# A change to a kernel

A Trainium2 kernel in raw Bass for eight cores. Each change is traced through the code before it is run; then its result is given, and at the end why.

## The inputs

From the reference program:

~~~python
kernel_name = 'mk_recurrent_d1_jaxref_r8_26de62'
~~~

The reference program's inputs, by name, type and shape, before any split over the cores:

~~~text
L0_attn_hidden_states: float32 [2, 1024, 512]
L0_attn_up_w: float32 [128, 512]
L0_attn_gate_w: float32 [128, 512]
L0_attn_local_point: float32 [128]
L0_attn_local_approx_output: float32 [512, 128]
L0_attn_fuse_weight: float32 [512, 128, 6]
L0_attn_discount_factor: float32 [6]
L0_attn_ffn_gate_w: float32 [1248, 512]
L0_attn_ffn_up_w: float32 [1248, 512]
L0_attn_ffn_down_w: float32 [512, 1248]
L0_ffn_gate_t: int32 [1792, 512]
L0_ffn_up_t: int32 [1792, 512]
L0_ffn_down_t: int32 [512, 1792]
L0_ffn_gate_s: float32 [1792]
L0_ffn_up_s: float32 [1792]
L0_ffn_down_s: float32 [512]
~~~

## The kernel

This version passes the check below.

~~~python
import math
from contextlib import ExitStack
import concourse.bass as bass
from concourse import mybir
P = 128
F32 = mybir.dt.float32
F32R = mybir.dt.float32r
F16 = mybir.dt.float16
I32 = mybir.dt.int32
ALU = mybir.AluOpType
ACT = mybir.ActivationFunctionType
CORES = 8
ALL_ROWS = 2048
ROWS = ALL_ROWS // CORES
RT = ROWS // P
H = 512
KT = H // P
S = 128
G = 6
FA, FB = 1792, 1248
JA = FA // P
JB = (FB + P - 1) // P
CW = KT * P
CHUNK = 3 * CW
GATE, UP, DOWN = PARTS = tuple(slice(i * CW, (i + 1) * CW) for i in range(3))
ORDER = "BBBABAABAABAABABAABAAAAB"
UNITS = len(ORDER)
NTH = [ORDER[:u].count(ORDER[u]) for u in range(UNITS)]
UNIT_A = [u for u in range(UNITS) if ORDER[u] == "A"]
UNIT_B = [u for u in range(UNITS) if ORDER[u] == "B"]
assert len(UNIT_A) == JA and len(UNIT_B) == JB
RAW = 6
INTS = 4
WD = 4
WB = 4
HB = 3
WARM = 23
SPLIT = 3
assert ORDER[:SPLIT] == "B" * SPLIT
TERM_AFTER = {u: n // 2 for n, u in enumerate(UNIT_A) if n % 2 == 0}
FUSE_AFTER = {u: n // 2 for n, u in enumerate(UNIT_A) if n % 2 == 1}
PROJECTION, DISTANCE = slice(0, CW), slice(CW, 2 * CW)
PROJECTION_HALVES = (slice(0, CW // 2), slice(CW // 2, CW))
DISTANCE_HALVES = (slice(CW, CW + CW // 2), slice(CW + CW // 2, 2 * CW))
LOCAL_PARTS = DISTANCE_HALVES + (PROJECTION,)
XS = 2.0 ** 11
HALF = H // 2
EPS = 1e-5
KEEP = 2.5
RESULTS = ((0, slice(0, H)), (1, slice(0, HALF)), (1, slice(HALF, H)))
WIDE = 4
GSC, USC, LP, DISC = 0, JA, 2 * JA, 2 * JA + 1
VEC = 2 * JA + 1 + G
def build(nc, x, wA, wB, wlocal, wfuse, vec, dscale, out):
    with ExitStack() as ctx:
        def sb(name, shape, dt):
            return ctx.enter_context(nc.sbuf_tensor(name, shape, dt))
        def psum(name):
            return ctx.enter_context(nc.psum_tensor(name, [P, 512], F32))
        def sem(name):
            return ctx.enter_context(nc.semaphore(name))
        xrow = sb("xrow", [P, RT, H], F32)
        xn = sb("xn", [P, RT, H], F32)
        res = xn
        xhi = sb("xhi", [P, KT, ROWS], F32R)
        xlo = sb("xlo", [P, KT, ROWS], F32R)
        xhi16 = sb("xhi16", [P, KT, ROWS], F16)
        xlo16 = sb("xlo16", [P, KT, ROWS], F16)
        bn = sb("bn", [P, RT, 6], F32)
        mv = sb("mv", [P, RT, 2], F32)
        negm = sb("negm", [P, 1], F32)
        rstd = sb("rstd", [P, RT], F32)
        eps = sb("eps", [P, 1], F32)
        unused = sb("unused", [P, 2], F32)
        ident = sb("ident", [P, P], F32)
        idle = sb("idle", [P, ROWS], F16)
        raw = sb("raw", [P, RAW, CHUNK], F32)
        wint = sb("wint", [P, INTS, 2 * CW], F16)
        wdown = sb("wdown", [P, WD, CW], F32R)
        whi = sb("whi", [P, WB, CHUNK], F32R)
        wlo = sb("wlo", [P, WB, CHUNK], F32R)
        lraw = sb("lraw", [P, 2 * CW], F32)
        lhi = sb("lhi", [P, 2 * CW], F32R)
        llo = sb("llo", [P, 2 * CW], F32R)
        fraw = sb("fraw", [P, G + 1, H], F32)
        fuse_flat = fraw[:, :, :].rearrange("p m h -> p (m h)")
        fhi = sb("fhi", [P, G + 1, H], F32R)
        flo = sb("flo", [P, G + 1, H], F32R)
        vecs = sb("vecs", [P, VEC], F32)
        em = sb("em", [P, G], F32)
        euler = sb("euler", [P, G], F32)
        minus = sb("minus", [P, G], F32)
        dsb = sb("dsb", [P, H], F32)
        sg = sb("sg", [P, 2, ROWS], F32)
        h32 = sb("h32", [P, 2, ROWS], F32)
        hhi = sb("hhi", [P, HB, ROWS], F32R)
        hlo = sb("hlo", [P, HB, ROWS], F32R)
        up = sb("up", [P, 2, ROWS], F32)
        delta = sb("delta", [P, ROWS], F32)
        near = sb("near", [P, ROWS], F32)
        thi = sb("thi", [P, G + 1, ROWS], F32R)
        tlo = sb("tlo", [P, G + 1, ROWS], F32R)
        g = lraw[:, :].rearrange("p (i h) -> p i h", i=RT)
        late = sb("late", [P, H], F32)
        pair = [(psum(f"gate{i}"), psum(f"up{i}")) for i in range(2)]
        turned = ctx.enter_context(nc.psum_tensor("turned", [P, KT, 512], F32))
        acc_a = [turned[:, i, :] for i in range(RT)]
        acc_b = [turned[:, RT + i, :] for i in range(RT)]
        last_banks = [bank[:, 0:HALF] for bank in pair[1]]
        s_x = [sem(f"s_x{i}") for i in range(RT)]
        s_vec = sem("s_vec")
        s_ds = sem("s_ds")
        s_local = [sem(f"s_local{i}") for i in range(3)]
        s_fuse = [sem(f"s_fuse{n}") for n in range(G // 2 + 1)]
        s_part = [[sem(f"s_part{u}_{p}") for p in range(3)] for u in range(SPLIT)]
        s_raw = [sem(f"s_raw{i}") for i in range(RAW)]
        s_out = [sem(f"s_out{i}") for i in range(RT + 1)]
        s_eps = sem("s_eps")
        s_idle = sem("s_idle")
        s_xhi16 = sem("s_xhi16")
        s_xlo16 = sem("s_xlo16")
        s_scales = sem("s_scales")
        s_zero = sem("s_zero")
        s_id = sem("s_id")
        s_bn = sem("s_bn")
        s_ag = sem("s_ag")
        s_sd = sem("s_sd")
        s_neg = sem("s_neg")
        s_rs = sem("s_rs")
        s_xn_pool = sem("s_xn_pool")
        s_xn_dve = sem("s_xn_dve")
        s_T = sem("s_T")
        s_xhi_act = sem("s_xhi_act")
        s_xhi_dve = sem("s_xhi_dve")
        s_xlo = sem("s_xlo")
        s_dhi = sem("s_dhi")
        s_dlo = sem("s_dlo")
        s_phi = sem("s_phi")
        s_plo = sem("s_plo")
        s_em = sem("s_em")
        s_pow = sem("s_pow")
        s_fhi = sem("s_fhi")
        s_flo = sem("s_flo")
        s_int = sem("s_int")
        s_wdown = sem("s_wdown")
        s_whi = [sem(f"s_whi{p}") for p in range(3)]
        s_wlo = [sem(f"s_wlo{p}") for p in range(3)]
        s_gate = sem("s_gate")
        s_up = sem("s_up")
        s_silu = sem("s_silu")
        s_free = sem("s_free")
        s_hhi = sem("s_hhi")
        s_hlo = sem("s_hlo")
        s_down = sem("s_down")
        s_dve = sem("s_dve")
        s_term = sem("s_term")
        s_ascaled = sem("s_ascaled")
        s_g = sem("s_g")
        s_s = sem("s_s")
        s_res = sem("s_res")
        block = ctx.enter_context(nc.Block())
        def banks(u):
            return pair[(u + 1) % 2]
        def landed(u, part):
            if u < SPLIT:
                return s_part[u][part], 16
            return s_raw[u % RAW], 16 * (u // RAW + (u % RAW >= SPLIT))
        def both(n):
            return slice(2 * n, 2 * n + 2)
        @block.sync
        def _(sp):
            def source(u):
                n = NTH[u]
                return (wA if ORDER[u] == "A" else wB)[:, n * CHUNK:(n + 1) * CHUNK]
            def target(u):
                to = raw[:, u % RAW, :]
                return to.bitcast(I32) if ORDER[u] == "A" else to
            for i in range(RT):
                sp.dma_start(xrow[:, i, :], x[i * P:(i + 1) * P, :]).then_inc(s_x[i], 16)
            for n, part in enumerate(LOCAL_PARTS):
                sp.dma_start(lraw[:, part], wlocal[:, part]).then_inc(s_local[n], 16)
            def third(u, p):
                sp.dma_start(target(u)[:, PARTS[p]], source(u)[:, PARTS[p]]).then_inc(s_part[u][p], 16)
            sp.wait_ge(s_x[0], 16)
            third(0, 0)
            third(0, 1)
            sp.dma_start(vecs[:, :], vec).then_inc(s_vec, 16)
            for u in (1, 2):
                third(u, 0)
                third(u, 1)
            third(0, 2)
            sp.dma_start(target(SPLIT), source(SPLIT)).then_inc(s_raw[SPLIT % RAW], 16)
            third(1, 2)
            third(2, 2)
            for u in range(SPLIT + 1, UNITS):
                before = u - RAW
                if before >= 0:
                    if ORDER[before] == "A":
                        sp.wait_ge(s_int, NTH[before] + 1)
                        sp.wait_ge(s_wdown, NTH[before] + 1)
                    else:
                        for p in range(3):
                            sp.wait_ge(s_wlo[p], NTH[before] + 1)
                sp.dma_start(target(u), source(u)).then_inc(s_raw[u % RAW], 16)
                if u in FUSE_AFTER and FUSE_AFTER[u] % 2 == 0:
                    m = FUSE_AFTER[u]
                    pieces = slice(m * H, min(m + 2, G + 1) * H)
                    sp.dma_start(fuse_flat[:, pieces], wfuse[:, pieces]).then_inc(s_fuse[m // 2], 16)
            sp.dma_start(dsb[:, :], dscale).then_inc(s_ds, 16)
            for n, (i, cols) in enumerate(RESULTS):
                sp.wait_ge(s_res, n + 1)
                sp.dma_start(out[i * P:(i + 1) * P, cols], res[:, i, cols]).then_inc(s_out[n], 16)
            for n in range(len(RESULTS)):
                sp.wait_ge(s_out[n], 16)
        @block.gpsimd
        def _(pool):
            pool.memset(ident[:, :], 0.0).then_inc(s_zero, 1)
            pool.wait_ge(s_zero, 1)
            pool.affine_select(out=ident[:, :], in_=ident[:, :], compare_op=ALU.not_equal, fill=1.0, base=0,
                               pattern=[[-1, P]], channel_multiplier=1).then_inc(s_id, 1)
            pool.memset(euler[:, :], math.e).then_inc(s_pow, 1)
            pool.wait_ge(s_neg, 1)
            pool.wait_ge(s_rs, 1)
            pool.tensor_scalar(xn[:, 0, 0:HALF], xrow[:, 0, 0:HALF], negm[:, 0:1], rstd[:, 0:1], ALU.add, ALU.mult)\
                .then_inc(s_xn_pool, 1)
            for n, part in enumerate(DISTANCE_HALVES):
                pool.wait_ge(s_local[n], 16)
                pool.tensor_scalar(lhi[:, part], lraw[:, part], 1.0, 1.0, ALU.mult, ALU.mult).then_inc(s_dhi, 1)
            for n, part in enumerate(DISTANCE_HALVES):
                pool.wait_ge(s_dhi, n + 1)
                pool.tensor_tensor(llo[:, part], lraw[:, part], lhi[:, part].bitcast(F32), ALU.subtract).then_inc(s_dlo, 1)
            pool.wait_ge(s_vec, 16)
            pool.tensor_scalar(minus[:, :], vecs[:, DISC:DISC + G], -1.0, 1.0, ALU.mult, ALU.mult).then_inc(s_pow, 1)
            pool.wait_ge(s_pow, 2)
            pool.tensor_tensor(minus[:, 1:G], minus[:, 1:G], vecs[:, DISC:DISC + G - 1], ALU.add).then_inc(s_pow, 1)
            pool.wait_ge(s_pow, 3)
            pool.tensor_tensor(em[:, :], euler[:, :], minus[:, :], ALU.pow).then_inc(s_em, 1)
        @block.scalar
        def _(act):
            def integers_down(u):
                a = NTH[u]
                act.wait_ge(*landed(u, 2))
                if a >= WD:
                    act.wait_ge(s_down, UNIT_A[a - WD] + 1)
                act.activation(wdown[:, a % WD, :], raw[:, u % RAW, DOWN].bitcast(I32), ACT.Copy).then_inc(s_wdown, 1)
            def weights_high(u, p):
                b = NTH[u]
                act.wait_ge(*landed(u, p))
                if b >= WB and p == 0:
                    act.wait_ge(s_down, UNIT_B[b - WB] + 1)
                act.activation(whi[:, b % WB, PARTS[p]], raw[:, u % RAW, PARTS[p]], ACT.Copy).then_inc(s_whi[p], 1)
            def fuse_high(m):
                act.wait_ge(s_fuse[m // 2], 16)
                act.activation(fhi[:, m, :], fraw[:, m, :], ACT.Copy).then_inc(s_fhi, 1)
            act.wait_ge(s_eps, 1)
            act.activation(unused[:, 0:1], eps[:, :], ACT.Sqrt)
            for i in range(RT):
                act.wait_ge(s_ag, i + 1)
                act.activation(rstd[:, i:i + 1], mv[:, i, 1:2], ACT.Sqrt, bias=eps[:, 0:1]).then_inc(s_sd, 1)
                if i == 0:
                    act.activation(negm[:, :], mv[:, 0, 0:1], ACT.Copy, scale=-1.0).then_inc(s_neg, 1)
            act.activation(unused[:, 1:2], eps[:, :], ACT.Silu)
            for k in (1, 3):
                act.wait_ge(s_T, k + 1)
                act.activation(xhi[:, k, :], turned[:, k, 0:ROWS], ACT.Copy).then_inc(s_xhi_act, 1)
            act.wait_ge(s_local[2], 16)
            for part in PROJECTION_HALVES:
                act.activation(lhi[:, part], lraw[:, part], ACT.Copy).then_inc(s_phi, 1)
            weights_high(0, 0)
            weights_high(0, 1)
            for n in range(2):
                act.wait_ge(s_xlo, n + 1)
                act.activation(xhi16[:, both(n), :], turned[:, both(n), 0:ROWS], ACT.Copy, scale=XS).then_inc(s_xhi16, 1)
            weights_high(1, 0)
            weights_high(1, 1)
            for u in range(UNITS):
                coming = ORDER[u + 2] if u + 2 < UNITS else None
                if u == UNIT_A[0]:
                    act.wait_ge(s_scales, 2)
                act.wait_ge(s_gate, u + 2)
                act.activation(sg[:, u % 2, :], banks(u)[0][:, 0:ROWS], ACT.Silu,
                               scale=vecs[:, GSC + NTH[u]:GSC + NTH[u] + 1] if ORDER[u] == "A" else 1.0).then_inc(s_silu, 1)
                if coming == "B":
                    weights_high(u + 2, 0)
                act.wait_ge(s_free, u + 2)
                if u >= HB:
                    act.wait_ge(s_down, u - HB + 1)
                act.activation(hhi[:, u % HB, :], h32[:, u % 2, :], ACT.Copy).then_inc(s_hhi, 1)
                if coming == "A":
                    integers_down(u + 2)
                if coming == "B":
                    weights_high(u + 2, 1)
                if u < SPLIT:
                    weights_high(u, 2)
                if coming == "B" and u + 2 >= SPLIT:
                    weights_high(u + 2, 2)
                if u in FUSE_AFTER:
                    fuse_high(FUSE_AFTER[u])
            for i in range(RT):
                act.wait_ge(s_ascaled, i + 1)
                act.activation(g[:, i, :], g[:, i, :], ACT.Silu).then_inc(s_g, 1)
        @block.vector
        def _(dve):
            steps = [0]
            def link(ins):
                steps[0] += 1
                ins.then_inc(s_dve, 1)
                dve.wait_ge(s_dve, steps[0])
            def stats(i):
                dve.wait_ge(s_x[i], 16)
                dve.bn_stats(bn[:, i, :], xrow[:, i, :]).then_inc(s_bn, 1)
            def aggregate(i):
                dve.wait_ge(s_bn, i + 1)
                dve.bn_aggr(mv[:, i, :], bn[:, i, :]).then_inc(s_ag, 1)
            def inverse(i):
                dve.wait_ge(s_sd, i + 1)
                dve.reciprocal(rstd[:, i:i + 1], rstd[:, i:i + 1]).then_inc(s_rs, 1)
            def normalised(i, cols):
                dve.tensor_scalar(xn[:, i, cols], xrow[:, i, cols], mv[:, i, 0:1], rstd[:, i:i + 1], ALU.subtract, ALU.mult)\
                    .then_inc(s_xn_dve, 1)
            def projection_low():
                dve.wait_ge(s_phi, 2)
                dve.tensor_tensor(llo[:, PROJECTION], lraw[:, PROJECTION], lhi[:, PROJECTION].bitcast(F32), ALU.subtract)\
                    .then_inc(s_plo, 1)
            def weights_low(u, p):
                b, part = NTH[u], PARTS[p]
                if b >= WB and p == 0:
                    dve.wait_ge(s_down, UNIT_B[b - WB] + 1)
                dve.wait_ge(s_whi[p], b + 1)
                dve.tensor_tensor(wlo[:, b % WB, part], raw[:, u % RAW, part], whi[:, b % WB, part].bitcast(F32),
                                  ALU.subtract).then_inc(s_wlo[p], 1)
            def integers(u):
                a = NTH[u]
                dve.wait_ge(*landed(u, 1))
                if a >= INTS:
                    dve.wait_ge(s_up, UNIT_A[a - INTS] + 2)
                dve.tensor_scalar(wint[:, a % INTS, :], raw[:, u % RAW, 0:2 * CW].bitcast(I32), 1.0, None, ALU.mult)\
                    .then_inc(s_int, 1)
            def fuse_low(m):
                dve.wait_ge(s_fhi, m + 1)
                dve.tensor_tensor(flo[:, m, :], fraw[:, m, :], fhi[:, m, :].bitcast(F32), ALU.subtract).then_inc(s_flo, 1)
            def local_out():
                distance, projection = banks(-1)
                dve.wait_ge(s_vec, 16)
                dve.wait_ge(s_gate, 1)
                dve.tensor_scalar(delta[:, :], distance[:, 0:ROWS], vecs[:, LP:LP + 1], None, ALU.subtract).then_inc(s_dve, 1)
                dve.wait_ge(s_up, 1)
                dve.tensor_scalar(up[:, 0, :], projection[:, 0:ROWS], 1.0, None, ALU.mult).then_inc(s_free, 1)
                steps[0] += 1
                dve.wait_ge(s_dve, steps[0])
                dve.wait_ge(s_free, 1)
            def nearby():
                link(dve.scalar_tensor_tensor(out=near[:, :], in0=delta[:, :], scalar=KEEP, in1=delta[:, :],
                                              op0=ALU.is_le, op1=ALU.mult))
                link(dve.scalar_tensor_tensor(out=near[:, :], in0=delta[:, :], scalar=-KEEP, in1=near[:, :],
                                              op0=ALU.is_ge, op1=ALU.mult))
            def term(m):
                old, new = up[:, (m + 1) % 2, :], up[:, m % 2, :]
                if m:
                    if m == 1:
                        dve.wait_ge(s_em, 1)
                    link(dve.scalar_tensor_tensor(out=new, in0=old, scalar=em[:, m - 1:m], in1=(near if m == 5 else delta)[:, :],
                                                  op0=ALU.mult, op1=ALU.mult))
                link(dve.tensor_scalar(thi[:, m, :], new, 1.0, None, ALU.mult))
                dve.tensor_tensor(tlo[:, m, :], new, thi[:, m, :].bitcast(F32), ALU.subtract).then_inc(s_term, 1)
            dve.memset(idle[:, :], 0.0).then_inc(s_idle, 1)
            dve.memset(eps[:, :], EPS).then_inc(s_eps, 1)
            stats(0)
            aggregate(0)
            stats(1)
            inverse(0)
            aggregate(1)
            dve.wait_ge(s_rs, 1)
            normalised(0, slice(HALF, H))
            inverse(1)
            dve.wait_ge(s_rs, 2)
            normalised(1, slice(0, HALF))
            normalised(1, slice(HALF, H))
            for k in (0, 2):
                dve.wait_ge(s_T, k + 1)
                dve.tensor_scalar(xhi[:, k, :], turned[:, k, 0:ROWS], 1.0, None, ALU.mult).then_inc(s_xhi_dve, 1)
            for n in range(2):
                dve.wait_ge(s_xhi_act, n + 1)
                dve.wait_ge(s_xhi_dve, n + 1)
                dve.tensor_tensor(xlo[:, both(n), :], turned[:, both(n), 0:ROWS], xhi[:, both(n), :].bitcast(F32), ALU.subtract)\
                    .then_inc(s_xlo, 1)
            projection_low()
            weights_low(0, 0)
            weights_low(0, 1)
            local_out()
            weights_low(1, 0)
            weights_low(1, 1)
            dve.wait_ge(s_vec, 16)
            for scales in (slice(GSC, GSC + JA), slice(USC, USC + JA)):
                dve.tensor_scalar(vecs[:, scales], vecs[:, scales], 1.0 / XS, None, ALU.mult).then_inc(s_scales, 1)
            dve.wait_ge(s_scales, 2)
            for u in range(UNITS):
                coming = ORDER[u + 2] if u + 2 < UNITS else None
                dve.wait_ge(s_up, u + 2)
                dve.wait_ge(s_silu, u + 1)
                dve.scalar_tensor_tensor(out=h32[:, u % 2, :], in0=banks(u)[1][:, 0:ROWS],
                                         scalar=vecs[:, USC + NTH[u]:USC + NTH[u] + 1] if ORDER[u] == "A" else 1.0,
                                         in1=sg[:, u % 2, :], op0=ALU.mult, op1=ALU.mult).then_inc(s_free, 1)
                if u == 0:
                    for n in range(2):
                        dve.wait_ge(s_xhi16, n + 1)
                        dve.scalar_tensor_tensor(out=xlo16[:, both(n), :], in0=turned[:, both(n), 0:ROWS], scalar=XS,
                                                 in1=xhi16[:, both(n), :], op0=ALU.mult, op1=ALU.subtract).then_inc(s_xlo16, 1)
                if coming == "A":
                    integers(u + 2)
                if coming == "B":
                    weights_low(u + 2, 0)
                dve.wait_ge(s_hhi, u + 1)
                dve.tensor_tensor(hlo[:, u % HB, :], h32[:, u % 2, :], hhi[:, u % HB, :].bitcast(F32), ALU.subtract)\
                    .then_inc(s_hlo, 1)
                if coming == "B":
                    weights_low(u + 2, 1)
                if u < SPLIT:
                    weights_low(u, 2)
                if coming == "B" and u + 2 >= SPLIT:
                    weights_low(u + 2, 2)
                if u == SPLIT:
                    nearby()
                if u in TERM_AFTER:
                    term(TERM_AFTER[u])
                if u in FUSE_AFTER:
                    fuse_low(FUSE_AFTER[u])
            dve.wait_ge(s_ds, 16)
            dve.wait_ge(s_down, UNIT_A[-1] + 1)
            for i in range(RT):
                dve.tensor_tensor(g[:, i, :], acc_a[i][:, :], dsb[:, :], ALU.mult).then_inc(s_ascaled, 1)
            def scaled(dst, part, i, cols):
                link(dve.tensor_tensor(dst, part, g[:, i, cols], ALU.mult))
            dve.wait_ge(s_g, RT)
            every = slice(0, H)
            for i in range(RT):
                dve.wait_ge(s_s, i + 1)
                scaled(res[:, i, :], acc_b[i][:, :], i, every)
                whole = dve.tensor_tensor(res[:, i, :], res[:, i, :], xrow[:, i, :], ALU.add)
                if i == 0:
                    whole.then_inc(s_res, 1)
                else:
                    link(whole)
            for n, (i, cols) in enumerate(RESULTS[1:]):
                dve.wait_ge(s_s, RT + n + 1)
                scaled(late[:, cols], last_banks[n], i, cols)
                dve.tensor_tensor(res[:, i, cols], res[:, i, cols], late[:, cols], ALU.add).then_inc(s_res, 1)
        @block.tensor
        def _(pe):
            def keep_warm(n):
                for _ in range(n):
                    pe.matmul(pair[1][0][:, 0:ROWS], idle[:, 0:P], idle[:, :], start=True, stop=True)
            def times(bank, w, rows, first=False, final=False):
                for k in range(KT):
                    ins = pe.matmul(bank[:, 0:ROWS], w[:, k * P:(k + 1) * P], rows[:, k, :],
                                    start=(first and k == 0), stop=(final and k == KT - 1))
                return ins
            def some(bank, w, rows, k, first=False, final=False):
                return pe.matmul(bank[:, 0:ROWS], w[:, k * P:(k + 1) * P], rows[:, k, :], start=first, stop=final)
            def local_and_first():
                distance, projection = banks(-1)
                gate, up_bank = banks(0)
                for k in range(KT):
                    pe.wait_ge(s_dhi, k // 2 + 1)
                    pe.wait_ge(s_xhi_act if k % 2 else s_xhi_dve, k // 2 + 1)
                    some(distance, lhi[:, DISTANCE], xhi, k, first=(k == 0))
                pe.wait_ge(s_dlo, 1)
                for k in (0, 1):
                    some(distance, llo[:, DISTANCE], xhi, k)
                pe.wait_ge(s_xlo, 1)
                for k in (0, 1):
                    some(distance, lhi[:, DISTANCE], xlo, k)
                pe.wait_ge(s_dlo, 2)
                for k in (2, 3):
                    some(distance, llo[:, DISTANCE], xhi, k)
                for k in range(KT):
                    pe.wait_ge(s_phi, k // 2 + 1)
                    some(projection, lhi[:, PROJECTION], xhi, k, first=(k == 0))
                pe.wait_ge(s_xlo, 2)
                some(distance, lhi[:, DISTANCE], xlo, 2)
                some(distance, lhi[:, DISTANCE], xlo, 3, final=True).then_inc(s_gate, 1)
                times(projection, lhi[:, PROJECTION], xlo)
                pe.wait_ge(s_plo, 1)
                times(projection, llo[:, PROJECTION], xhi, final=True).then_inc(s_up, 1)
                pe.wait_ge(s_whi[0], 1)
                times(gate, whi[:, 0, GATE], xhi, first=True)
                times(gate, whi[:, 0, GATE], xlo)
                pe.wait_ge(s_whi[1], 1)
                times(up_bank, whi[:, 0, UP], xhi, first=True)
                pe.wait_ge(s_wlo[0], 1)
                times(gate, wlo[:, 0, GATE], xhi, final=True).then_inc(s_gate, 1)
                times(up_bank, whi[:, 0, UP], xlo)
                pe.wait_ge(s_wlo[1], 1)
                times(up_bank, wlo[:, 0, UP], xhi, final=True).then_inc(s_up, 1)
            def gate_up(u):
                n = NTH[u]
                pe.wait_ge(s_free, u)
                gate, up_bank = banks(u)
                if ORDER[u] == "A":
                    w = wint[:, n % INTS, :]
                    pe.wait_ge(s_int, n + 1)
                    if n == 0:
                        pe.wait_ge(s_xlo16, 2)
                    times(gate, w[:, GATE], xhi16, first=True)
                    times(gate, w[:, GATE], xlo16, final=True).then_inc(s_gate, 1)
                    times(up_bank, w[:, UP], xhi16, first=True)
                    times(up_bank, w[:, UP], xlo16, final=True).then_inc(s_up, 1)
                else:
                    hi, lo = whi[:, n % WB, :], wlo[:, n % WB, :]
                    pe.wait_ge(s_wlo[0], n + 1)
                    times(gate, hi[:, GATE], xhi, first=True)
                    times(gate, hi[:, GATE], xlo)
                    times(gate, lo[:, GATE], xhi, final=True).then_inc(s_gate, 1)
                    pe.wait_ge(s_wlo[1], n + 1)
                    times(up_bank, hi[:, UP], xhi, first=True)
                    times(up_bank, hi[:, UP], xlo)
                    times(up_bank, lo[:, UP], xhi, final=True).then_inc(s_up, 1)
            def down_passes(u):
                n = NTH[u]
                if ORDER[u] == "A":
                    wd = wdown[:, n % WD, :]
                    return [(hhi, wd), (hlo, wd)]
                wd = whi[:, n % WB, DOWN]
                return [(hhi, wd), (hlo, wd), (hhi, wlo[:, n % WB, DOWN])]
            def down(u):
                n = NTH[u]
                pe.wait_ge(s_hlo, u + 1)
                if ORDER[u] == "A":
                    pe.wait_ge(s_wdown, n + 1)
                    acc, last = acc_a, n == JA - 1
                else:
                    pe.wait_ge(s_wlo[2], n + 1)
                    if n == 0:
                        pe.wait_ge(s_xlo16, 2)
                    acc, last = acc_b, False
                passes = down_passes(u)
                for i in range(RT):
                    for p, (h, w) in enumerate(passes):
                        ins = pe.matmul(acc[i][:, :], h[:, u % HB, i * P:(i + 1) * P], w,
                                        start=(n == 0 and p == 0), stop=(last and p == len(passes) - 1))
                ins.then_inc(s_down, 1)
            def taylor(bank, i, cols, terms, start, final):
                rows = slice(i * P, (i + 1) * P)
                for m in terms:
                    for p, (a, w) in enumerate(((thi, fhi), (tlo, fhi), (thi, flo))):
                        ins = pe.matmul(bank, a[:, m, rows], w[:, m, cols], start=(start and m == terms[0] and p == 0),
                                        stop=(final and m == terms[-1] and p == 2))
                return ins
            def last_down(bank, i, cols):
                rows, u = slice(i * P, (i + 1) * P), UNITS - 1
                passes = down_passes(u)
                for p, (h, w) in enumerate(passes):
                    ins = pe.matmul(bank, h[:, u % HB, rows], w[:, cols], start=False, stop=(p == len(passes) - 1))
                return ins
            pe.wait_ge(s_idle, 1)
            keep_warm(WARM)
            pe.wait_ge(s_id, 1)
            for k in (2, 3, 0, 1):
                if k < KT // 2:
                    pe.wait_ge(s_xn_pool, 1)
                else:
                    pe.wait_ge(s_xn_dve, 1)
                pe.transpose(turned[:, k, 0:P], xn[:, 0, k * P:(k + 1) * P], ident[:, :])
            for k in range(KT):
                pe.wait_ge(s_xn_dve, k // 2 + 2)
                pe.transpose(turned[:, k, P:2 * P], xn[:, 1, k * P:(k + 1) * P], ident[:, :]).then_inc(s_T, 1)
            local_and_first()
            for u in range(1, UNITS):
                gate_up(u)
                if u >= 2:
                    down(u - 2)
            down(UNITS - 2)
            pe.wait_ge(s_wlo[2], JB)
            pe.wait_ge(s_term, G + 1)
            pe.wait_ge(s_flo, G + 1)
            every = slice(0, H)
            taylor(acc_b[0], 0, every, range(G + 1), False, False)
            pe.wait_ge(s_hlo, UNITS)
            last_down(acc_b[0], 0, every).then_inc(s_s, 1)
            taylor(acc_b[1], 1, every, range(WIDE), False, True).then_inc(s_s, 1)
            pe.wait_ge(s_free, UNITS)
            for bank, (i, cols) in zip(last_banks, RESULTS[1:]):
                taylor(bank, i, cols, range(WIDE, G + 1), True, False)
                last_down(bank, i, cols).then_inc(s_s, 1)
def kernel(**inputs):
    import numpy as np
    import concourse.bacc as bacc
    from concourse.bass_utils import run_bass_kernel_spmd as run
    def pad_tiles(w, tiles):
        return np.concatenate([w, np.zeros((tiles * P - w.shape[0], w.shape[1]), w.dtype)])
    def first(w, tiles):
        return pad_tiles(w, tiles).reshape(tiles, P, KT, P).transpose(3, 0, 2, 1).reshape(P, tiles, CW)
    def second(w, tiles):
        return pad_tiles(w.T, tiles).reshape(tiles, P, H).transpose(1, 0, 2)
    def chunks(gate, up, down, tiles):
        return np.stack([first(gate, tiles), first(up, tiles), second(down, tiles)], axis=2).reshape(P, tiles * CHUNK)
    a = {k: np.asarray(v) for k, v in inputs.items()}
    shared = {
        "wA": chunks(a["L0_ffn_gate_t"], a["L0_ffn_up_t"], a["L0_ffn_down_t"], JA),
        "wB": chunks(a["L0_attn_ffn_gate_w"], a["L0_attn_ffn_up_w"], a["L0_attn_ffn_down_w"], JB),
        "wlocal": np.concatenate([first(a["L0_attn_up_w"], 1)[:, 0], first(a["L0_attn_gate_w"], 1)[:, 0]], axis=1),
        "wfuse": np.concatenate([a["L0_attn_local_approx_output"].T[:, None], a["L0_attn_fuse_weight"].transpose(1, 2, 0)],
                                axis=1).reshape(P, (G + 1) * H),
        "vec": np.concatenate([a["L0_ffn_gate_s"].reshape(JA, P).T, a["L0_ffn_up_s"].reshape(JA, P).T,
                               a["L0_attn_local_point"].reshape(P, 1),
                               np.broadcast_to(a["L0_attn_discount_factor"], (P, G))], axis=1),
        "dscale": np.broadcast_to(a["L0_ffn_down_s"], (P, H)),
    }
    shared = {k: np.ascontiguousarray(v) for k, v in shared.items()}
    rows = a["L0_attn_hidden_states"].reshape(CORES, ROWS, H)
    maps = [{"x": np.ascontiguousarray(rows[c]), **shared} for c in range(CORES)]
    nc = bacc.Bacc("TRN2", target_bir_lowering=False, num_devices=CORES)
    order = ("x", "wA", "wB", "wlocal", "wfuse", "vec", "dscale")
    args = [nc.dram_tensor(f"in_{k}", maps[0][k].shape, mybir.dt.from_np(maps[0][k].dtype), kind="ExternalInput").ap()
            for k in order]
    out = nc.dram_tensor("out", (ROWS, H), F32, kind="ExternalOutput").ap()
    build(nc, *args, out)
    r = run(nc, [{f"in_{k}": v for k, v in m.items()} for m in maps], core_ids=list(range(CORES)))
    return np.concatenate([r.results[c]["out"] for c in range(CORES)]).reshape(2, ALL_ROWS // 2, H)
~~~

## The check

Each version is built for the chip and then run in the instruction-level simulator with its race detector on. The run must end, and the outputs must be finite and agree with the reference within bounds. A version can fail by a data race, a semaphore race, a deadlock, NaN or inf, wrong values, a read of memory that it has not written, or a refusal by the build. The simulator fills memory that was never written with NaN and refuses most reads of bytes that still belong to an earlier tile.

## Change 1, to the kernel above

~~~diff
--- before.py
+++ after.py
@@ -71,7 +71,7 @@
         negm = sb("negm", [P, 1], F32)
         rstd = sb("rstd", [P, RT], F32)
         eps = sb("eps", [P, 1], F32)
-        unused = sb("unused", [P, 2], F32)
+        unused = sb("unused", [P, 6], F32)
         ident = sb("ident", [P, P], F32)
         idle = sb("idle", [P, ROWS], F16)
         raw = sb("raw", [P, RAW, CHUNK], F32)
@@ -111,8 +111,10 @@
         s_vec = sem("s_vec")
         s_ds = sem("s_ds")
         s_local = [sem(f"s_local{i}") for i in range(3)]
-        s_fuse = [sem(f"s_fuse{n}") for n in range(G // 2 + 1)]
+        s_fuse = [sem(f"s_fuse{n}") for n in range(G // 3 + 1)]
         s_part = [[sem(f"s_part{u}_{p}") for p in range(3)] for u in range(SPLIT)]
+        s_downs = sem("s_downs")
+        s_touch = sem("s_touch")
         s_raw = [sem(f"s_raw{i}") for i in range(RAW)]
         s_out = [sem(f"s_out{i}") for i in range(RT + 1)]
         s_eps = sem("s_eps")
@@ -162,6 +164,8 @@
         def banks(u):
             return pair[(u + 1) % 2]
         def landed(u, part):
+            if 0 < u < SPLIT and PARTS[part] == DOWN:
+                return s_downs, 16
             if u < SPLIT:
                 return s_part[u][part], 16
             return s_raw[u % RAW], 16 * (u // RAW + (u % RAW >= SPLIT))
@@ -190,8 +194,8 @@
                 third(u, 1)
             third(0, 2)
             sp.dma_start(target(SPLIT), source(SPLIT)).then_inc(s_raw[SPLIT % RAW], 16)
-            third(1, 2)
-            third(2, 2)
+            downs = wB.rearrange("p (n c) -> p n c", c=CHUNK)[:, 1:SPLIT, DOWN]
+            sp.dma_start(raw[:, 1:SPLIT, DOWN], downs).then_inc(s_downs, 16)
             for u in range(SPLIT + 1, UNITS):
                 before = u - RAW
                 if before >= 0:
@@ -202,10 +206,10 @@
                         for p in range(3):
                             sp.wait_ge(s_wlo[p], NTH[before] + 1)
                 sp.dma_start(target(u), source(u)).then_inc(s_raw[u % RAW], 16)
-                if u in FUSE_AFTER and FUSE_AFTER[u] % 2 == 0:
+                if u in FUSE_AFTER and FUSE_AFTER[u] % 3 == 0:
                     m = FUSE_AFTER[u]
-                    pieces = slice(m * H, min(m + 2, G + 1) * H)
-                    sp.dma_start(fuse_flat[:, pieces], wfuse[:, pieces]).then_inc(s_fuse[m // 2], 16)
+                    pieces = slice(m * H, min(m + 3, G + 1) * H)
+                    sp.dma_start(fuse_flat[:, pieces], wfuse[:, pieces]).then_inc(s_fuse[m // 3], 16)
             sp.dma_start(dsb[:, :], dscale).then_inc(s_ds, 16)
             for n, (i, cols) in enumerate(RESULTS):
                 sp.wait_ge(s_res, n + 1)
@@ -250,8 +254,10 @@
                     act.wait_ge(s_down, UNIT_B[b - WB] + 1)
                 act.activation(whi[:, b % WB, PARTS[p]], raw[:, u % RAW, PARTS[p]], ACT.Copy).then_inc(s_whi[p], 1)
             def fuse_high(m):
-                act.wait_ge(s_fuse[m // 2], 16)
+                act.wait_ge(s_fuse[m // 3], 16)
                 act.activation(fhi[:, m, :], fraw[:, m, :], ACT.Copy).then_inc(s_fhi, 1)
+            for n, w in enumerate((wlocal, wB)):
+                act.dma_start(unused[0:P // 8, 2 * n + 2:2 * n + 4], w.rearrange("(e r) c -> e r c", r=8)[:, 0, 0:2]).then_inc(s_touch, 16)
             act.wait_ge(s_eps, 1)
             act.activation(unused[:, 0:1], eps[:, :], ACT.Sqrt)
             for i in range(RT):
~~~

### Trace

**Step 1. The hunks.**
- `unused` goes from `[P, 2]` to `[P, 6]` F32: 16 more bytes per partition.
- `s_fuse` shrinks from `G // 2 + 1` = 4 to `G // 3 + 1` = 3 semaphores; `s_downs` and `s_touch` are new.
- `landed` returns `(s_downs, 16)` for units 1 and 2 with part 2.
- SP: `third(1, 2)` and `third(2, 2)` become one DMA into `raw[:, 1:SPLIT, DOWN]`.
- SP: fuse loads run at m divisible by 3, up to three pieces each, on `s_fuse[m // 3]`.
- ACT: `fuse_high` waits on `s_fuse[m // 3]`; two small DMAs into `unused` run before the first wait, adding 16 each to `s_touch`.

**Step 2. SBUF space.** The sum in bytes per partition:
- xrow, xn, xhi, xlo are 4096 each and xhi16, xlo16 are 2048 each: 20480.
- bn 48, mv 16, negm 4, rstd 8, eps 4, unused 24, ident 512, idle 512: 1128, running 21608.
- raw 6·1536·4 = 36864, wint 8192, wdown 8192: 74856.
- whi and wlo 24576 each: 124008.
- lraw, lhi, llo 4096 each: 136296.
- fraw, fhi, flo 14336 each: 179304.
- vecs 35·4 = 140, em, euler, minus 72: 179516.
- dsb 2048, sg 2048, h32 2048, hhi 3072, hlo 3072: 191804.
- up 2048, delta 1024, near 1024, thi and tlo 7168 each, late 2048: 212284.

The Trainium skill's SBUF page gives 224 KiB less 16 KiB of DMA scratch, about 208 KiB. The margin is about 550 bytes. Rounding every small tensor up to 32 bytes gives 212448; in that case `unused` takes 32 bytes before and after, so nothing grows. Rounding to 64 gives 212736. The space holds in each of these.

**Step 3. Shapes of the combined down load.** `wB` is `[128, JB * CHUNK]` with JB = 10 and CHUNK = 1536. The rearranged view is `[128, 10, 1536]`, and `[:, 1:3, 1024:1536]` is `[128, 2, 512]`. The target `raw[:, 1:3, 1024:1536]` is also `[128, 2, 512]`. Do unit numbers and B numbers agree? `ORDER` begins "BBB", so units 1 and 2 have NTH 1 and 2, and slots 1 and 2. Column 1·1536+1024 is what `source(1)[:, DOWN]` gave, and likewise for unit 2. Both sides are F32, so no cast is asked of SP's DMA. On the SBUF side dim 0 is the partition and the later steps stay in its row. The same bytes land in the same places.

**Step 4. Who waits for those bytes.** The first reader is ACT in `weights_high(u, 2)`, which runs `act.wait_ge(*landed(u, p))`. For u = 0, `0 < u` is false and the result is `s_part[0][2]`, still raised by `third(0, 2)`. For u = 1 and 2, `PARTS[2] == DOWN` compares equal slices and gives `s_downs >= 16`. Parts 0 and 1 do not equal DOWN and keep their `s_part`. Only one DMA raises `s_downs`, so 16 means it has fully landed. DVE reads `raw` in `weights_low(u, 2)` after `s_whi[2] >= b + 1`, which follows the ACT read. `integers` calls `landed` only for A units, all at u >= 3.

**Step 5. Slot reuse.** Can unit 7 overwrite slot 1 while the combined DMA is running? At u = 7, `before` is 1, a B unit, and SP waits `s_wlo[p] >= 2` for every p. `s_wlo[2]` = 2 needs DVE's read for unit 1, after `s_whi[2]` = 2, after `s_downs` = 16. Unit 8 waits for 3 in the same way. The first trip, u = 4, has `before` = -2 and writes slot 4, outside slots 1:3. `target(3)` is slot 3. The chain is closed. The combined DMA also names no byte of the GATE or UP parts, which `third(1, 0)` and its siblings write.

**Step 6. Fuse loads.** JA = 14, so `FUSE_AFTER` maps the odd-numbered A units n = 1, 3, …, 13 to m = 0…6.
- m = 0 loads pieces 0..3 on `s_fuse[0]`.
- m = 3 loads pieces 3..6 on `s_fuse[1]`.
- m = 6 loads pieces 6..min(9, 7) = 6..7 on `s_fuse[2]`.

The index stays at or below 2, within the three semaphores, and the pieces cover 0..7 once. ACT at m = 1 and 2 waits for `s_fuse[0]`, at m = 4 and 5 for `s_fuse[1]`, at m = 6 for `s_fuse[2]`. DVE's `fuse_low` waits `s_fhi >= m + 1` before it reads `fraw[:, m, :]`. PE waits `s_flo >= G + 1`, and seven increments still come. No piece is overwritten after its load.

**Step 7. Could the new fuse placement deadlock?** ACT's `fuse_high(3)` runs after unit UNIT_A[7]. SP issues the load at that same u, after waiting for units up to u - 6, whose conversions ACT reached earlier in its own stream. The other pieces are issued at or before the trip they had. No wait is added that points forward.

**Step 8. The ACT DMAs.** `wlocal` is `[128, 1024]`; with r = 8 the view is `[16, 8, 1024]`, and `[:, 0, 0:2]` is `[16, 2]`. The target `unused[0:16, 2:4]` or `[0:16, 4:6]` is `[16, 2]`. `wB` behaves alike with 15360 columns. All are F32 with 8-byte contiguous runs, and the DMA page of the Trainium skill makes ACT an HWDGE issuer for plain copies. The ACT instructions write `unused[:, 0:1]` and `unused[:, 1:2]`, apart from columns 2..5. Nothing reads columns 2..5, and the DRAM inputs are only read.

**Step 9. `s_touch`.** Two DMAs in flight share it, which would be dangerous for a wait at 16. Every `wait_ge` in the text names another semaphore, so no wait can be met by the wrong increment. Nothing waits for these DMAs at the end either. Their data is unused, and they start at the head of ACT's queue, far before the output DMAs. ACT's first wait, `s_eps >= 1`, comes from DVE, whose memset of `eps` does not depend on ACT. The printed lines show no builder check against an unawaited DMA.

**Step 10. Semaphore count.** The total changes by -1 + 2 = +1. The declared names stay under 100, well below 256. `s_part[1][2]` and `s_part[2][2]` are left with neither increment nor wait.

**Step 11. Weighing.** No fault was found. The riskiest new access is ACT's read of `raw[:, 1, DOWN]` and `raw[:, 2, DOWN]`, closed by `return s_downs, 16` against the single DMA that raises it. What doubt remains lies in the unawaited `s_touch` and the margin of about 550 bytes. The forecast is a pass.

Verdict before the run: it passes the check (chance of passing: 93 in 100).

### Result

The version failed with a semaphore race.

~~~text
SemaphoreRace: The program ends on core 0 but no engine of the core is ordered after these semaphore increments. Wait for each on core 0 before the program ends (a plain Pool drain also waits for Pool's own DMAs):
  semaphore $120 s_touch: Activation (I-172) (incremented it to 16), Activation (I-173) (incremented it to 32)
~~~

## Trying a fix

The message says that on core 0 no engine is ordered after the two increments of `s_touch` ($120), which Activation's I-172 and I-173 raise to 16 and then 32. They are the two turns of the added `act.dma_start(unused[0:P // 8, ...)...then_inc(s_touch, 16)`, 2 · 16 = 32. No `wait_ge` names `s_touch`, so the program can end with either DMA outstanding. Step 9 saw the missing wait but took unused data and an early issue as enough; neither orders completion. A repair can supply one wait for 32; with both DMAs on `s_touch` a wait for 16 would not do, since 16 could be made up from parts of both DMAs. ACT could hold it, but SP already waits for the output DMAs at its end, where the wait delays no issue. `s_downs` and the three `s_fuse` semaphores are awaited by ACT.

~~~diff
--- before.py
+++ after.py
@@ -217,4 +217,5 @@
             for n in range(len(RESULTS)):
                 sp.wait_ge(s_out[n], 16)
+            sp.wait_ge(s_touch, 32)
         @block.gpsimd
         def _(pool):
~~~

SP's last instruction now waits for both full increments, 16 + 16 = 32, so the end of the program follows both ACT DMAs. They are issued before any ACT wait, so the new wait cannot close a cycle. It adds no buffer and no semaphore. The remaining risk is a fault in the combined down load or the three-piece fuse loads that the first message hid; their waits and slices agree with the printed readers, so a pass is likely. Chance of passing: 95 in 100.

The patched version passed the check.

The run confirms that a wait for the whole total at the end of SP's stream satisfies the check; the patched version was not run on a chip. It also shows no second fault behind the first, though the combined down load and the fuse loads were not tested alone. The patch cures the fault: SP is really ordered after both DMAs. It gives up only the freedom to end earlier; the end of ACT's stream would serve too.

## Why change 1 failed

The rule that decides the case comes from the message: each increment by a DMA has to have some engine of its core ordered after it when the program ends, whether or not the data is used. The Trainium skill's DMA page supports the premise that only the completion semaphore at its full count shows that a DMA has landed. Before the change these lines needed no such wait: `unused` was written by ACT's own activations alone, and no DMA touched it.

On a chip, the output would not be harmed by the data: columns 2 to 5 of `unused` are never read. The DMAs start at the head of ACT's queue and very likely land long before the outputs.

The trace in hindsight. Step 9 went wrong. It found the deciding fact, "Nothing waits for these DMAs at the end either", and dismissed it because "The printed lines show no builder check against an unawaited DMA". That closed a step on the absence of a rule. Its argument about the shared semaphore covered only whether a wait could be met wrongly, while a semaphore race also includes a DMA's increment that no engine is ordered after at the end.

The printed code gave a strong hint. Every other semaphore that a DMA raises has a wait, and SP ends with `sp.wait_ge(s_out[n], 16)` for each output, after which no SP work follows in the failing version. The patched version adds its wait there.

Step 7 is incomplete: the slot waits `s_int` and `s_wlo` are raised by DVE, not by ACT's conversions. Its conclusion that no deadlock arises still stands. The byte total of 212284 and the semaphore bound recount correctly. The trace named no second fault, and the run of the patched version showed none.

To carry over. When a change adds a DMA that raises a semaphore in raw Bass, check that some engine of the same core is ordered after its full increment before the program ends, even when nothing reads the data. A wait for the semaphore's full total does this, and for Pool's own DMAs the message names a plain Pool drain as well. This checker reports a missing order as a semaphore race.
